# A change to a kernel

A Trainium2 kernel in raw Bass. Each change is traced through the code before it is run; then its result is given, and at the end why.

## The inputs

The reference program's inputs, by name, type and shape:

~~~text
x: float32 [8, 512, 256]
ctx_768: float32 [8, 1024, 192]
L0_xattn_w_q: float32 [256, 1024]
L0_xattn_w_kv: float32 [192, 2048]
L0_xattn_w_out: float32 [1024, 256]
L0_xattn_b_out: float32 [256]
L0_ffn_Wr: float32 [256, 8]
L0_ffn_br: float32 [8]
L0_ffn_W1: float32 [8, 256, 256]
L0_ffn_b1: float32 [8, 256]
L0_ffn_W2: float32 [8, 256, 256]
L0_ffn_b2: float32 [8, 256]
L1_xattn_q_w: float32 [256, 256]
L1_xattn_q_b: float32 [256]
L1_xattn_k_w: float32 [256, 192]
L1_xattn_k_b: float32 [256]
L1_xattn_v_w: float32 [256, 192]
L1_xattn_v_b: float32 [256]
L1_xattn_o_w: float32 [256, 256]
L1_xattn_o_b: float32 [256]
L1_ffn_W_in: float32 [256, 1024]
L1_ffn_b_in: float32 [1024]
L1_ffn_W_out: float32 [1024, 256]
L1_ffn_b_out: float32 [256]
~~~

## The kernel

This version passes the check below. Parts that the changes do not touch are left out, as marked.

~~~python
from contextlib import ExitStack
import concourse.bass as bass
from concourse import mybir
F32 = mybir.dt.float32
F32R = mybir.dt.float32r
I32 = mybir.dt.int32
U32 = mybir.dt.uint32
ALU = mybir.AluOpType
ACT = mybir.ActivationFunctionType
AX = mybir.AxisListType
P = 128
B, NQ, D = 8, 512, 256
NK, DC = 1024, 192
DC1 = DC - P
QT = NQ // P
KT = NK // P
DCH = D // P
EPS = 1e-5
# ... lines 19 to 25 stand in the diff
NG, GH = 4, 4
QD = 32
JQ = D // HD1
SCALE1 = HD1 ** -0.5
FF = 1024
FFT = FF // P
MAGIC = 12582912.0
TINY = 1e-8
GBLK = B * QT
class Pair:
    def __init__(self, b, p, half, parity):
        self.g = b * NP + p
        self.p = p
        self.set = parity
        self.loads = b * (NP // 2) + half + 1
def pair(b, p):
    return Pair(b, p, p // 2, p % 2)
def pair_in_loop(b, h, u):
    return Pair(b, 2 * h + 1 + u, h + (u + 1) // 2, (1 + u) % 2)
def normalise_rows(nc, dve, xb, stats, mv, veps, rstd, xn, s_ln, s_rstd, b, count):
    for qt in range(QT):
        nc.vector.bn_stats(stats[:, qt, :], xb[qt]).then_inc(s_ln, 1)
    dve.wait_ge(s_ln, 14 * b + 4)
    nc.vector.memset(veps[:], 0.0).then_inc(s_ln, 1)
    for qt in range(QT):
        nc.vector.bn_aggr(mv[:, qt, :], stats[:, qt, :]).then_inc(s_ln, 1)
    dve.wait_ge(s_ln, 14 * b + 9)
    nc.vector.tensor_scalar(veps[:], mv[:, :, 1], EPS, None, ALU.add).then_inc(s_ln, 1)
    dve.wait_ge(s_rstd, count)
    for qt in range(QT):
        nc.vector.tensor_scalar(xn[:, qt, :], xb[qt], mv[:, qt, 0:1], rstd[:, qt:qt + 1],
                                ALU.subtract, ALU.mult).then_inc(s_ln, 1)
def first_attention(nc, x_sb, ident, ones, mhalf, d):
    with ExitStack() as ctx:
        def sb(name, shape, dt=F32):
            return ctx.enter_context(nc.sbuf_tensor("a0_" + name, shape, dt))
        def psum(name, shape):
            return ctx.enter_context(nc.psum_tensor("a0_" + name, shape, F32))
        def sem(name):
            return ctx.enter_context(nc.semaphore("a0_" + name))
        ctxT = sb("ctxT", [P, 2, NK])
        wv = sb("wv", [P, 2, H0 * HD0])
        wq = sb("wq", [P, 2, DCH, P])
        wk = sb("wk", [P, 2, 2, P])
        wout = sb("wout", [P, NP, D])
        bout = sb("bout", [P, D])
        stats = sb("stats", [P, QT, 6])
        mv = sb("mv", [P, QT, 2])
        veps = sb("veps", [P, QT])
        rstd = sb("rstd", [P, QT])
        xn = sb("xn", [P, QT, D])
        xnT = sb("xnT", [P, DCH, NQ])
        v_all = sb("v_all", [P, KT, H0 * HD0])
        v_pair = sb("v_pair", [P, 2, KT, P])
        k_hh = sb("k_hh", [P, 2, 2, NK], F32R)
        k_lm = sb("k_lm", [P, 2, 2, NK], F32R)
# ... lines 82 to 91 stand in the diff
        ps_o = psum("o", [P, NQ])
        ps_x = psum("x", [P, NQ])
        s_const = sem("const")
        s_ctx = sem("ctx_loaded")
        s_w = [sem("w_loaded0"), sem("w_loaded1")]
        s_vp = [sem("v_pair0"), sem("v_pair1")]
        s_ln = sem("ln_steps")
        s_rstd = sem("rstd")
        s_bias = sem("bias_added")
        s_tr = sem("transposed")
        s_xnT = sem("xnT_ready")
        s_vps = sem("v_projected")
        s_va = sem("v_kept_by_act")
        s_vd = sem("v_kept_by_dve")
        s_kq = sem("kq_projected")
        s_hi = sem("kq_split_hi")
# ... lines 108 to 113 stand in the diff
        s_exp = sem("exp_done")
        s_pv = sem("pv_done")
        s_acc = sem("sums_added")
        s_sel = sem("selectors")
        s_oraw = sem("o_raw_kept")
        s_den = sem("den_done")
        s_rec = sem("recip_done")
        s_ot = sem("oT_ready")
        s_out = sem("out_projected")
        s_x = sem("x_updated")
        block = ctx.enter_context(nc.Block())
        @block.sync
        def _(sp):
            sp.dma_start(ident[:], d["ident"]).then_inc(s_const, 16)
            for b in range(B):
                sp.dma_start(x_sb[:, b * QT:(b + 1) * QT, :],
                             d["x"].rearrange("(t p) f -> p t f", p=P)[:, b * QT:(b + 1) * QT, :]
                             ).then_inc(s_const, 16)
            sp.dma_start(wv[:, 0, :], d["wv"][0:P, :]).then_inc(s_const, 16)
            sp.dma_start(wv[0:DC1, 1, :], d["wv"][P:DC, :]).then_inc(s_const, 16)
            sp.dma_start(wout[:], d["wout"].rearrange("(h p) f -> p h f", p=P)).then_inc(s_const, 16)
            sp.dma_start(bout[:], d["bout"]).then_inc(s_const, 16)
            def load_w(pr, col):
                u = pr.set
                sp.dma_start(wq[:, u], d["wq"][bass.ds(col, 1)].rearrange("a (c k) n -> k (a c) n", k=P)
                             ).then_inc(s_w[u], 16)
                sp.dma_start(wk[:, u, 0, :], d["wk"][bass.ds(col, 1), 0:P, :].rearrange("a k n -> k (a n)")
                             ).then_inc(s_w[u], 16)
                sp.dma_start(wk[0:DC1, u, 1, :],
                             d["wk"][bass.ds(col, 1), P:DC, :].rearrange("a k n -> k (a n)")
                             ).then_inc(s_w[u], 16)
# ... lines 145 to 161 stand in the diff
                load_next(pair(b, 1))
# ... lines 163 to 171 stand in the diff
                    keys = slice(n * 512, (n + 1) * 512)
# ... lines 173 to 196 stand in the diff
                                   ident[:], start=True, stop=True)
                mm.then_inc(s_mrow, 1)
# ... lines 199 to 207 stand in the diff
            def probs_v(pr, t):
                pe.wait_ge(s_exp, KT * pr.g + t + 1)
                for hd in range(2):
                    mm = pe.matmul(ps_o[hd * HD0:(hd + 1) * HD0, :],
                                   v_pair[:, pr.set, t, hd * HD0:(hd + 1) * HD0], prob[:, t % RING, hd, :],
# ... lines 213 to 305 stand in the diff
                u = nx.set
                act.wait_ge(s_kq, 3 * nx.g + 2)
                for hd in range(2):
                    rows = slice(hd * HD0, (hd + 1) * HD0)
                    nc.scalar.copy(k_hh[rows, u, hd, :], ps_m[rows, :, :].rearrange("p a n -> p (a n)")).then_inc(s_hi, 1)
# ... lines 311 to 357 stand in the diff
                    dve.wait_ge(s_hi, 8 * nx.g + 1 + hd)
                    rows = slice(hd * HD0, (hd + 1) * HD0)
                    nc.vector.tensor_tensor(k_lm[0:HD0, u, hd, :],
                                            ps_m[rows, :, :].rearrange("p a n -> p (a n)"),
                                            k_hh[rows, u, hd, :], ALU.subtract).then_inc(s_lo, 1)
                for hd in range(2):
                    dve.wait_ge(s_hi, 8 * nx.g + 3 + hd)
# ... lines 365 to 379 stand in the diff
                nc.vector.tensor_tensor(oT[:, pr.p, :] if isinstance(pr.p, int) else
                                        oT[:, bass.ds(pr.p, 1), :].rearrange("p a n -> p (a n)"),
                                        o_raw[:], recip[:], ALU.mult).then_inc(s_ot, 1)
# ... lines 383 to 452 stand in the diff
            return ctx.enter_context(nc.sbuf_tensor("e_" + name, shape, dt))
        def psum(name, shape):
            return ctx.enter_context(nc.psum_tensor("e_" + name, shape, F32))
        def sem(name):
            return ctx.enter_context(nc.semaphore("e_" + name))
        x8 = sb("x8", [B, D])
        st8 = sb("st8", [B, 6])
        mv8 = sb("mv8", [B, 2])
        ve8 = sb("ve8", [B, 1])
        rs8 = sb("rs8", [B, 1])
        xn8 = sb("xn8", [B, D])
        x8T = sb("x8T", [P, DCH, B])
        wr = sb("wr", [P, DCH, NE])
        br = sb("br", [B, NE])
        logits = sb("logits", [B, NE])
        top = sb("top", [B, 8])
        chosen = sb("chosen", [B, 8], U32)
        chosen_row = sb("chosen_row", [1, B * 8], U32)
        stats = sb("stats", [P, QT, 6])
        mv = sb("mv", [P, QT, 2])
        veps = sb("veps", [P, QT])
        rstd = sb("rstd", [P, QT])
        xn = sb("xn", [P, QT, D])
        xnT = sb("xnT", [P, DCH, B * NQ])
        w1 = sb("w1", [P, 2, 2, DCH, D])
# ... lines 478 to 482 left out
        ps_tr = psum("tr", [P, DCH, NQ])
        ps_h = psum("h", [P, 2, NQ])
        ps_y = psum("y", [P, QT, 512])
        s_const = sem("const")
# ... lines 487 to 491 left out
        s_ln = sem("ln_steps")
        s_rstd = sem("rstd")
        s_tr = sem("transposed")
        s_xnT = sem("xnT_ready")
# ... lines 496 to 500 left out
        s_x = sem("x_updated")
        block = ctx.enter_context(nc.Block())
        @block.sync
        def _(sp):
            sp.dma_start(wr[:], d["wr"].rearrange("(c k) n -> k c n", k=P)).then_inc(s_const, 16)
            sp.dma_start(br[:], d["br"]).then_inc(s_const, 16)
            sp.dma_start(x8[:], x_sb[0:1, 0:GBLK:QT, :]).then_inc(s_x8, 16)
# ... lines 508 to 510 left out
            with sp.Fori(0, B // 2) as i:
                for u in range(2):
                    sp.wait_ge(s_x, QT * (2 * i + u - 2) + 2 * QT)
                    for k in range(2):
                        e = sp.value_load(chosen_row[0:1, bass.ds((2 * i + u) * 8 + k, 1)],
                                          min_val=0, max_val=NE - 1)
                        one = bass.ds(e, 1)
# ... lines 518 to 526 left out
        def _(pe):
            pe.wait_ge(s_rt, 4)
            for c in range(DCH):
                mm = pe.transpose(ps_y[:, 0, c * B:(c + 1) * B], xn8[:, c * P:(c + 1) * P], ident[0:B, 0:B])
            mm.then_inc(s_re, 1)
            pe.wait_ge(s_rt, 5)
            pe.wait_ge(s_const, 32)
            for c in range(DCH):
                mm = pe.matmul(ps_y[0:B, 1, 0:NE], x8T[:, c, :], wr[:, c, :], start=(c == 0), stop=(c == DCH - 1))
            mm.then_inc(s_re, 1)
            with pe.Fori(0, B) as b:
                pe.wait_ge(s_ln, 14 * (b + 1))
                pe.wait_ge(s_xnT, b)
                for c in range(DCH):
                    for qt in range(QT):
                        mm = pe.transpose(ps_tr[:, c, qt * P:(qt + 1) * P], xn[:, qt, c * P:(c + 1) * P], ident[:])
                mm.then_inc(s_tr, 1)
            pe.wait_ge(s_rt, 8)
            with pe.Fori(0, B // 2) as i:
                for u in range(2):
                    b = 2 * i + u
                    pe.wait_ge(s_xnT, b + 1)
                    pe.wait_ge(s_w[u], 128 * (i + 1))
                    for k in range(2):
                        for ft in range(FT):
                            n = 2 * k + ft
                            pe.wait_ge(s_g, 4 * b + n - 1 if n > 0 else 4 * b)
                            for c in range(DCH):
# ... lines 555 to 559 left out
                    pe.wait_ge(s_x, QT * b)
# ... lines 561 to 566 left out
        def _(act):
            with act.Fori(0, B) as b:
                act.wait_ge(s_tr, b + 1)
                nc.scalar.copy(xnT[:, :, bass.ds(b * NQ, NQ)], ps_tr[:]).then_inc(s_xnT, 1)
# ... lines 571 to 581 left out
        def _(dve):
# ... lines 583 to 587 left out
            nc.vector.tensor_scalar(ve8[:], mv8[:, 1:2], EPS, None, ALU.add).then_inc(s_rt, 1)
# ... lines 589 to 594 left out
            dve.wait_ge(s_const, 32)
            nc.vector.tensor_tensor(logits[:], ps_y[0:B, 1, 0:NE], br[:], ALU.add).then_inc(s_rt, 1)
# ... lines 597 to 600 left out
            with dve.Fori(0, B) as b:
                xb = [x_sb[:, bass.ds(b * QT + qt, 1), :].rearrange("p a f -> p (a f)") for qt in range(QT)]
                dve.wait_ge(s_tr, b)
                normalise_rows(nc, dve, xb, stats, mv, veps, rstd, xn, s_ln, s_rstd, b, b + 1)
            with dve.Fori(0, B) as b:
                for qt in range(QT):
# ... lines 607 to 610 left out
                    nc.vector.scalar_tensor_tensor(xq, ps_y[:, qt, 0:D], 0.5, xq, ALU.mult, ALU.add
                                                   ).then_inc(s_x, 1)
        @block.gpsimd
        def _(pool):
            pool.wait_ge(s_rt, 3)
            nc.gpsimd.tensor_tensor(rs8[:], ve8[:], mhalf[0:B, 0:1], ALU.pow).then_inc(s_rp, 1)
            with pool.Fori(0, B) as b:
                pool.wait_ge(s_ln, 14 * b + 10)
                nc.gpsimd.tensor_tensor(rstd[:], veps[:], mhalf[:, 0:QT], ALU.pow).then_inc(s_rstd, 1)
            with pool.Fori(0, B // 2) as i:
                for u in range(2):
# ... lines 622 to 630 left out
                    xb = x_sb[:, bass.ds(b * QT, QT), :]
                    nc.gpsimd.tensor_tensor(xb, xb, bias[:].unsqueeze(1).to_broadcast([P, QT, D]),
                                            ALU.subtract).then_inc(s_bt, 1)
def second_attention(nc, x_sb, ident, mhalf, d, x_dram):
    with ExitStack() as ctx:
        def sb(name, shape, dt=F32):
            return ctx.enter_context(nc.sbuf_tensor("a1_" + name, shape, dt))
        def psum(name, shape):
            return ctx.enter_context(nc.psum_tensor("a1_" + name, shape, F32))
        def sem(name):
            return ctx.enter_context(nc.semaphore("a1_" + name))
        RB = 3
        ctxT = sb("ctxT", [P, 2, NK])
        wqp = sb("wqp", [P, DCH, NG, P])
        wvp = sb("wvp", [P, 2, NG, P])
        wv = sb("wv", [P, 2, D])
# ... lines 647 to 651 left out
        stats = sb("stats", [P, QT, 6])
        mv = sb("mv", [P, QT, 2])
        veps = sb("veps", [P, QT])
        rstd = sb("rstd", [P, QT])
        xn = sb("xn", [P, QT, D])
        xnT = sb("xnT", [P, DCH, NQ])
        v_all = sb("v_all", [P, KT, H1, QD])
# ... lines 659 to 664 left out
        prob = sb("prob", [P, RB, GH, NQ])
# ... lines 666 to 668 left out
        oT = sb("oT", [P, DCH, NQ])
        mhalfs = sb("mhalves", [P, 2, QT, GH, 2])
        mcol = sb("mcol", [P, 2, QT, GH])
        ps_t = [psum(f"t{i}", [P, 2, NQ]) for i in range(2)]
        ps_m = psum("m", [P, 2, 512])
        ps_o = psum("o", [P, NQ])
        ps_x = psum("x", [P, NQ])
        s_const = sem("const")
        s_ctx = sem("ctx_loaded")
        s_ln = sem("ln_steps")
        s_rstd = sem("rstd")
        s_bias = sem("bias_added")
        s_tr = sem("transposed")
        s_xnT = sem("xnT_ready")
        s_vps = sem("v_projected")
        s_vk = sem("v_kept")
        s_kq = sem("vq_projected")
        s_hi = sem("vq_split_hi")
        s_lo = sem("vq_split_lo")
        s_st = [sem("stacked0"), sem("stacked1")]
        s_sel = sem("selectors")
        s_mx = sem("max_scores")
        s_max = sem("max_taken")
        s_mc = sem("max_combined")
        s_mrow = sem("max_rows")
        s_mkept = sem("max_rows_kept")
        s_qk = sem("scores")
        s_exp = sem("exp_done")
        s_pv = sem("pv_done")
        s_oraw = sem("o_raw_kept")
        s_rec = sem("recip_done")
        s_on = sem("o_normalised")
        s_otr = sem("o_transposed")
        s_ot = sem("oT_ready")
        s_out = sem("out_projected")
        s_x = sem("x_updated")
# ... lines 705 to 743 left out
        def _(pe):
            def project(G, n):
                for k in range(2):
                    keys = slice(k * 512, (k + 1) * 512)
                    pe.matmul(ps_m[:, k, :], wvp[:, 0, n, :], ctxT[:, 0, keys], start=True, stop=False)
                    pe.matmul(ps_m[:, k, :], wvp[0:DC1, 1, n, :], ctxT[0:DC1, 1, keys],
                              start=False, stop=True).then_inc(s_kq, 1)
                pe.matmul(ps_x[:], wqp[:, 0, n, :], xnT[:, 0, :], start=True, stop=False)
                pe.matmul(ps_x[:], wqp[:, 1, n, :], xnT[:, 1, :], start=False, stop=True).then_inc(s_kq, 1)
            def max_scores(G, u, c):
# ... lines 754 to 763 left out
            def max_rows(G, u):
                pe.wait_ge(s_mc, G + 1)
                for qt in range(QT):
                    mm = pe.matmul(ps_x[3 * QD:3 * QD + GH, qt * P:(qt + 1) * P], mcol[:, u, qt, :], ident[:],
                                   start=True, stop=True)
                mm.then_inc(s_mrow, 1)
            def scores(G, u, t, j):
                keys = slice(t * P, (t + 1) * P)
                if t > 0:
                    pe.wait_ge(s_exp, 2 * KT * G + 2 * t + j - 1)
                for h in range(2):
                    mm = pe.matmul(ps_t[j][:, h, :], vs[:, u, 2 * j + h, keys], qs[:, u, 2 * j + h, :],
                                   start=True, stop=True)
                mm.then_inc(s_qk, 1)
            def probs_v(G, n, t):
                pe.wait_ge(s_exp, 2 * KT * G + 2 * t + 2)
                for h in range(GH):
                    mm = pe.matmul(ps_o[QD * h:QD * (h + 1), :], v_all[:, t, GH * n + h, :],
                                   prob[:, t % RB, h, :], start=(t == 0), stop=(t == KT - 1))
                mm.then_inc(s_pv, 1)
            def attend(b, n, loads):
# ... lines 785 to 844 left out
        def _(act):
            def exps(G, t, j):
# ... lines 847 to 849 left out
                else:
                    last = max(s for s in range(KT) if s % RB == t)
# ... lines 852 to 854 left out
            def split_high(b, n):
                G, u = NG * b + n, n % 2
                act.wait_ge(s_st[u], STACK * (2 * b + n // 2))
                act.wait_ge(s_kq, 3 * G + 2)
                nc.scalar.activation(vh[:, u, :], ps_m[:].rearrange("p a n -> p (a n)"), ACT.Identity,
                                     bias=bvp[:, n:n + 1]).then_inc(s_hi, 1)
                act.wait_ge(s_kq, 3 * G + 3)
                nc.scalar.activation(qh[:, u, :], ps_x[:], ACT.Identity, bias=bqp[:, n:n + 1]).then_inc(s_hi, 1)
            def keep_max_rows(G, u):
                act.wait_ge(s_mrow, G + 1)
                nc.scalar.copy(qs[3 * QD:3 * QD + GH, u, :, :],
                               ps_x[3 * QD:3 * QD + GH, :].unsqueeze(1).to_broadcast([GH, GH, NQ])
                               ).then_inc(s_mkept, 1)
            act.wait_ge(s_const, 16 * NCONST)
            act.wait_ge(s_sel, 2 * GH + 5)
            with act.Fori(0, B) as b:
# ... lines 871 to 876 left out
                for n in range(NG):
                    G = NG * b + n
# ... lines 879 to 888 left out
        def _(dve):
            def split_low(b, n):
                G, u = NG * b + n, n % 2
                dve.wait_ge(s_st[u], STACK * (2 * b + n // 2))
                dve.wait_ge(s_hi, 2 * G + 1)
                nc.vector.scalar_tensor_tensor(vl[:, u, :], ps_m[:].rearrange("p a n -> p (a n)"),
                                               bvp[:, n:n + 1], vh[:, u, :], ALU.add, ALU.subtract
                                               ).then_inc(s_lo, 1)
                dve.wait_ge(s_hi, 2 * G + 2)
                nc.vector.scalar_tensor_tensor(ql[:, u, :], ps_x[:], bqp[:, n:n + 1], qh[:, u, :],
                                               ALU.add, ALU.subtract).then_inc(s_lo, 1)
            def take_max(G, u, c):
                qt, h, k = c // (2 * GH), c // 2 % GH, c % 2
                dve.wait_ge(s_mx, CMB * G + c + 1)
                nc.vector.tensor_reduce(mhalfs[:, u, qt, h, k:k + 1], ps_m[:, k, :], AX.X, ALU.max
                                        ).then_inc(s_max, 1)
# ... lines 905 to 908 left out
            def keep_o(G, n):
                dve.wait_ge(s_pv, KT * (G + 1) + RB)
                dve.wait_ge(s_on, G)
                nc.vector.transpose(o_rows[:].rearrange("p j f -> p (j f)"), ps_o[:]).then_inc(s_oraw, 1)
                dve.wait_ge(s_oraw, G + 1)
                nc.vector.reciprocal(recip[:], o_rows[:, :, HD1]).then_inc(s_rec, 1)
                dve.wait_ge(s_rec, G + 1)
                nc.vector.tensor_tensor(o_n[:, n, :].rearrange("p (j f) -> p j f", j=JQ), o_rows[:, :, 0:HD1],
                                        recip[:].unsqueeze(2).to_broadcast([P, JQ, HD1]), ALU.mult
                                        ).then_inc(s_on, 1)
# ... lines 919 to 928 left out
            with dve.Fori(0, B) as b:
# ... lines 930 to 940 left out
                for n in range(NG):
                    G = NG * b + n
# ... lines 943 to 974 left out
def quantised_layer(nc, ident, ones, mhalf, d, x_dram, out):
    x_view = x_dram.rearrange("(t p) f -> p t f", p=P)
    out_view = out.rearrange("(t p) f -> p t f", p=P)
    with ExitStack() as ctx:
        def sb(name, shape, dt=F32, to=ctx):
            return to.enter_context(nc.sbuf_tensor("f_" + name, shape, dt))
        def psum(name, shape, to=ctx):
            return to.enter_context(nc.psum_tensor("f_" + name, shape, F32))
        def sem(name):
            return ctx.enter_context(nc.semaphore("f_" + name))
        hid = sb("hid", [P, FFT, B * NQ])
        wout = sb("wout", [P, FFT, D])
# ... lines 987 to 1027 left out
            xnT = sb("xnT", [P, DCH, B * NQ], to=ab)
# ... lines 1029 to 1031 left out
                xn = sb("xn", [P, QT, D], to=a)
                stats = sb("stats", [P, QT, 6], to=a)
                mv = sb("mv", [P, QT, 2], to=a)
                veps = sb("veps", [P, QT], to=a)
                rstd = sb("rstd", [P, QT], to=a)
# ... lines 1037 to 1045 left out
                s_rstd = sem("rstd")
# ... lines 1047 to 1185 left out
        s_hi = sem("h_int_steps")
# ... lines 1187 to 1249 left out
def build(nc, d, out, phases=4):
    with ExitStack() as ctx:
        def sb(name, shape, to=ctx):
            return to.enter_context(nc.sbuf_tensor(name, shape, F32))
        ident = sb("ident", [P, P])
# ... lines 1255 to 1264 left out
            x_sb = sb("x_sb", [P, GBLK, D], resident)
# ... lines 1266 to 1322 left out
~~~

## The check

Each version is built for the chip and then run in the instruction-level simulator with its race detector on. The run must end, and the outputs must be finite and agree with the reference within bounds. A version can fail by a data race, a semaphore race, a deadlock, NaN or inf, wrong values, a read of memory that it has not written, or a refusal by the build. The simulator fills memory that was never written with NaN and refuses most reads of bytes that still belong to an earlier tile.

## Change 1, to the kernel above

~~~diff
--- before.py
+++ after.py
@@ -19,7 +19,8 @@
 H0, HD0 = 16, 64
 NP = H0 // 2
 SCALE0 = HD0 ** -0.5
-RING = 3
+MS = 4 * QT
+RING = 4
 NE = 8
 FT = D // P
 H1, HD1 = 16, 16
@@ -82,10 +83,11 @@
         q_hl = sb("q_hl", [P, 2, 2, NQ], F32R)
         q_hm = sb("q_hm", [P, 2, 2, NQ], F32R)
         prob = sb("prob", [P, RING, 2, NQ])
-        psum_acc = sb("prob_sum", [P, 2, NQ])
+        prob_sum = sb("prob_sum", [P, 2, 2, NQ])
         o_raw = sb("o_raw", [P, NQ])
         recip = sb("recip", [P, NQ])
         oT = sb("oT", [P, NP, NQ])
+        mhalves = sb("mhalves", [P, QT, 2, 2])
         mcol = sb("mcol", [P, 2, QT, 2])
         ps_t = [psum(f"t{i}", [P, 2, NQ]) for i in range(2)]
         ps_m = psum("m", [P, 2, 512])
@@ -108,6 +110,7 @@
         s_lo = sem("kq_split_lo")
         s_mx = sem("max_scores")
         s_max = sem("max_taken")
+        s_mcol = sem("max_of_halves")
         s_mrow = sem("max_rows")
         s_mkept = sem("max_rows_kept")
         s_qk = sem("scores")
@@ -145,17 +148,16 @@
             def load_next(nx):
                 sp.wait_ge(s_kq, 3 * nx.g - 3)
                 load_w(nx, nx.p)
-                sp.wait_ge(s_pv, KT * (nx.g - 1) + RING)
+                sp.wait_ge(s_pv, KT * nx.g)
                 sp.dma_start(v_pair[:, nx.set], v_all[:, :, bass.ds(nx.p * P, P)]).then_inc(s_vp[nx.set], 16)
-            with sp.Fori(0, B) as b:
-                first = pair(b, 0)
-                sp.wait_ge(s_kq, 3 * NP * b)
+            def load_batch(b):
                 sp.dma_start(ctxT[:, 0, :], d["ctxT"][bass.ds(b, 1), 0:P, :].rearrange("a k n -> k (a n)")
                              ).then_inc(s_ctx, 16)
                 sp.dma_start(ctxT[0:DC1, 1, :],
                              d["ctxT"][bass.ds(b, 1), P:DC, :].rearrange("a k n -> k (a n)")
                              ).then_inc(s_ctx, 16)
-                load_w(first, 0)
+                load_w(pair(b, 0), 0)
+            def batch(b, last):
                 sp.wait_ge(s_va, KT // 2 * (b + 1))
                 sp.wait_ge(s_vd, KT // 2 * (b + 1))
                 sp.dma_start(v_pair[:, 0], v_all[:, :, 0:P]).then_inc(s_vp[0], 16)
@@ -163,9 +165,23 @@
                 with sp.Fori(0, NP // 2 - 1) as h:
                     load_next(pair_in_loop(b, h, 1))
                     load_next(pair_in_loop(b, h, 2))
+                if not last:
+                    sp.wait_ge(s_kq, 3 * NP * (b + 1))
+                    load_batch(b + 1)
+            load_batch(0)
+            with sp.Fori(0, B - 1) as b:
+                batch(b, False)
+            batch(B - 1, True)
         @block.tensor
         def _(pe):
-            def project(g, pr):
+            def turn_queries(b):
+                pe.wait_ge(s_ln, 14 * (b + 1))
+                for c in range(DCH):
+                    for qt in range(QT):
+                        mm = pe.transpose(ps_m[:, c, qt * P:(qt + 1) * P], xn[:, qt, c * P:(c + 1) * P],
+                                          ident[:])
+                mm.then_inc(s_tr, 1)
+            def project(pr, before):
                 pe.wait_ge(s_w[pr.set], 48 * pr.loads)
                 u = pr.set
                 for n in range(2):
@@ -173,24 +189,22 @@
                     pe.matmul(ps_m[:, n, :], wk[:, u, 0, :], ctxT[:, 0, keys], start=True, stop=False)
                     pe.matmul(ps_m[:, n, :], wk[0:DC1, u, 1, :], ctxT[0:DC1, 1, keys],
                               start=False, stop=True).then_inc(s_kq, 1)
+                if before is not None:
+                    pe.wait_ge(s_rec, before.g + 1)
                 pe.matmul(ps_x[:], wq[:, u, 0, :], xnT[:, 0, :], start=True, stop=False)
                 pe.matmul(ps_x[:], wq[:, u, 1, :], xnT[:, 1, :], start=False, stop=True).then_inc(s_kq, 1)
             def max_scores(pr, c):
-                qt, hd = c // 2, c % 2
+                qt, hd, n = c // 4, c // 2 % 2, c % 2
                 u = pr.set
                 if c == 0:
                     pe.wait_ge(s_lo, 4 * pr.g + 2)
                     pe.wait_ge(s_hi, 8 * pr.g + 4)
-                else:
-                    pe.wait_ge(s_max, 8 * pr.g + c)
-                if c == 1:
-                    pe.wait_ge(s_hi, 8 * pr.g + 6)
-                for n in range(2):
-                    mm = pe.matmul(ps_m[:, n, :], q_hl[0:HD0, u, hd, qt * P:(qt + 1) * P],
-                                   k_hh[0:HD0, u, hd, n * 512:(n + 1) * 512], start=True, stop=True)
-                mm.then_inc(s_mx, 1)
+                elif c >= 2:
+                    pe.wait_ge(s_max, MS * pr.g + c - 1)
+                pe.matmul(ps_m[:, n, :], q_hl[0:HD0, u, hd, qt * P:(qt + 1) * P],
+                          k_hh[0:HD0, u, hd, n * 512:(n + 1) * 512], start=True, stop=True).then_inc(s_mx, 1)
             def max_rows(pr):
-                pe.wait_ge(s_max, 8 * pr.g + 8)
+                pe.wait_ge(s_mcol, pr.g + 1)
                 pe.wait_ge(s_lo, 4 * pr.g + 4)
                 for qt in range(QT):
                     mm = pe.matmul(ps_x[HD0:HD0 + 2, qt * P:(qt + 1) * P], mcol[:, pr.set, qt, :],
@@ -199,9 +213,16 @@
             def scores(pr, t):
                 u = pr.set
                 keys = slice(t * P, (t + 1) * P)
+                if t == 0:
+                    pe.wait_ge(s_hi, 8 * pr.g + 8)
+                if t >= 2:
+                    pe.wait_ge(s_exp, KT * pr.g + t - 1)
                 for hd in range(2):
                     pe.matmul(ps_t[t % 2][:, hd, :], k_hh[:, u, hd, keys], q_hl[:, u, hd, :],
                               start=True, stop=False)
+                for hd in range(2):
+                    if t == 0:
+                        pe.wait_ge(s_mkept, 2 * pr.g + 1 + hd)
                     mm = pe.matmul(ps_t[t % 2][:, hd, :], k_lm[0:HD0 + 2, u, hd, keys],
                                    q_hm[0:HD0 + 2, u, hd, :], start=False, stop=True)
                 mm.then_inc(s_qk, 1)
@@ -213,93 +234,100 @@
                                    start=(t == 0), stop=(t == KT - 1))
                 mm.then_inc(s_pv, 1)
             def denominators(pr):
-                pe.wait_ge(s_acc, (KT - 1) * (pr.g + 1) + 2)
+                pe.wait_ge(s_acc, (KT - 1) * (pr.g + 2))
                 for hd in range(2):
                     mm = pe.matmul(ps_x[hd * HD0:(hd + 1) * HD0, :], ones[:, 0:HD0],
-                                   psum_acc[:, hd, :], start=True, stop=True)
+                                   prob_sum[:, pr.set, hd, :], start=True, stop=True)
                 mm.then_inc(s_den, 1)
-            def attend(pr, before, nx):
-                pe.wait_ge(s_hi, 8 * pr.g + 8)
-                pe.wait_ge(s_mkept, 2 * pr.g + 2)
-                combos = {3: [0], 4: [1], 5: [2, 3], 6: [4, 5], 7: [6, 7]}
-                for t in range(KT):
-                    scores(pr, t)
-                    if t == 0 and nx is not None:
-                        project(pr.g, nx)
-                    if t == 1:
-                        pe.wait_ge(s_vp[pr.set], 16 * pr.loads)
-                        pe.wait_ge(s_oraw, pr.g)
-                    if t == 3 and before is not None:
-                        if nx is not None:
-                            pe.wait_ge(s_lo, 4 * nx.g + 4)
-                        denominators(before)
-                    if t >= 1:
-                        probs_v(pr, t - 1)
+            def attend(pr, before, nx, turned=None):
+                steps = {2: range(0, 1), 3: range(1, 4), 4: range(4, 8), 5: range(8, 12), 6: range(12, 16)}
+                scores(pr, 0)
+                if turned is not None:
+                    turn_queries(turned)
+                scores(pr, 1)
+                if before is not None:
+                    denominators(before)
+                if turned is not None:
+                    pe.wait_ge(s_xnT, turned + 1)
+                    pe.wait_ge(s_ctx, 32 * (turned + 1))
+                if nx is not None:
+                    project(nx, before)
+                pe.wait_ge(s_vp[pr.set], 16 * pr.loads)
+                pe.wait_ge(s_oraw, pr.g)
+                for t in range(1, KT):
+                    probs_v(pr, t - 1)
+                    if t + 1 < KT:
+                        scores(pr, t + 1)
                     if nx is not None:
-                        for c in combos.get(t, []):
+                        for c in steps.get(t, []):
                             max_scores(nx, c)
                 probs_v(pr, KT - 1)
                 if nx is not None:
-                    if before is not None:
-                        pe.wait_ge(s_rec, before.g + 1)
                     max_rows(nx)
-            pe.sem_inc(s_pv, RING)
-            pe.wait_ge(s_const, 16 * (B + 5))
-            pe.wait_ge(s_sel, 4)
-            with pe.Fori(0, B) as b:
-                pe.wait_ge(s_ln, 14 * (b + 1))
-                for c in range(DCH):
-                    for qt in range(QT):
-                        mm = pe.transpose(ps_t[0][:, c, qt * P:(qt + 1) * P], xn[:, qt, c * P:(c + 1) * P],
-                                          ident[:])
-                mm.then_inc(s_tr, 1)
-                pe.wait_ge(s_xnT, b + 1)
-                pe.wait_ge(s_ctx, 32 * (b + 1))
-                first = pair(b, 0)
-                project(first.g, first)
-                for t in range(KT):
-                    if t >= 2:
-                        s = s_va if t % 2 == 0 else s_vd
-                        pe.wait_ge(s, KT // 2 * b + t // 2)
-                    for n in range(2):
-                        cols = slice(n * 512, (n + 1) * 512)
-                        pe.matmul(ps_t[t % 2][:, n, :], ctxT[:, 0, t * P:(t + 1) * P], wv[:, 0, cols],
-                                  start=True, stop=False)
-                        mm = pe.matmul(ps_t[t % 2][:, n, :], ctxT[0:DC1, 1, t * P:(t + 1) * P],
-                                       wv[0:DC1, 1, cols], start=False, stop=True)
-                    mm.then_inc(s_vps, 1)
-                    if t >= 2:
-                        max_scores(first, t - 2)
-                max_scores(first, 6)
-                max_scores(first, 7)
-                max_rows(first)
+            def project_v(b, t):
+                if t >= 2:
+                    pe.wait_ge(s_va if t % 2 == 0 else s_vd, KT // 2 * b + t // 2)
+                for n in range(2):
+                    cols = slice(n * 512, (n + 1) * 512)
+                    pe.matmul(ps_t[t % 2][:, n, :], ctxT[:, 0, t * P:(t + 1) * P], wv[:, 0, cols],
+                              start=True, stop=False)
+                    mm = pe.matmul(ps_t[t % 2][:, n, :], ctxT[0:DC1, 1, t * P:(t + 1) * P],
+                                   wv[0:DC1, 1, cols], start=False, stop=True)
+                mm.then_inc(s_vps, 1)
+            def project_out(b):
+                pe.wait_ge(s_ot, NP * (b + 1))
+                for qt in range(QT):
+                    bank = ps_o[:] if qt < 2 else ps_m[:, 0, :]
+                    for hp in range(NP):
+                        mm = pe.matmul(bank[:, qt % 2 * D:(qt % 2 + 1) * D], oT[:, hp, qt * P:(qt + 1) * P],
+                                       wout[:, hp, :], start=(hp == 0), stop=(hp == NP - 1))
+                    mm.then_inc(s_out, 1)
+                pe.wait_ge(s_x, QT * (b + 1))
+            def batch(b, last):
                 pe.wait_ge(s_va, KT // 2 * (b + 1))
                 pe.wait_ge(s_vd, KT // 2 * (b + 1))
-                attend(first, None, pair(b, 1))
+                attend(pair(b, 0), None, pair(b, 1))
                 with pe.Fori(0, NP // 2 - 1) as h:
                     for u in range(2):
                         attend(pair_in_loop(b, h, u), pair_in_loop(b, h, u - 1), pair_in_loop(b, h, u + 1))
-                attend(pair(b, NP - 1), pair(b, NP - 2), None)
-                pe.wait_ge(s_rec, NP * b + NP - 1)
-                denominators(pair(b, NP - 1))
-                pe.wait_ge(s_ot, NP * (b + 1))
-                for qt in range(QT):
-                    for hp in range(NP):
-                        mm = pe.matmul(ps_t[qt // 2][:, qt % 2, 0:D], oT[:, hp, qt * P:(qt + 1) * P],
-                                       wout[:, hp, :], start=(hp == 0), stop=(hp == NP - 1))
-                    mm.then_inc(s_out, 1)
-                pe.wait_ge(s_x, QT * (b + 1))
+                if last:
+                    attend(pair(b, NP - 1), pair(b, NP - 2), None)
+                    pe.wait_ge(s_rec, NP * b + NP - 1)
+                    denominators(pair(b, NP - 1))
+                else:
+                    attend(pair(b, NP - 1), pair(b, NP - 2), pair(b + 1, 0), turned=b + 1)
+                    for t in range(KT):
+                        if t == 2:
+                            pe.wait_ge(s_mkept, 2 * NP * (b + 1) + 2)
+                            denominators(pair(b, NP - 1))
+                        project_v(b + 1, t)
+                project_out(b)
+            pe.sem_inc(s_pv, KT)
+            pe.sem_inc(s_den, 2)
+            pe.wait_ge(s_const, 16 * (B + 5))
+            pe.wait_ge(s_sel, 4)
+            turn_queries(0)
+            pe.wait_ge(s_xnT, 1)
+            pe.wait_ge(s_ctx, 32)
+            first = pair(0, 0)
+            project(first, None)
+            for t in range(KT):
+                project_v(0, t)
+                if t >= 1:
+                    max_scores(first, 2 * t - 2)
+                    max_scores(first, 2 * t - 1)
+            max_scores(first, MS - 2)
+            max_scores(first, MS - 1)
+            max_rows(first)
+            with pe.Fori(0, B - 1) as b:
+                batch(b, False)
+            batch(B - 1, True)
         @block.scalar
         def _(act):
             def exps(pr, t):
                 act.wait_ge(s_qk, KT * pr.g + t + 1)
-                if t >= RING:
-                    act.wait_ge(s_pv, KT * pr.g + t - RING + 1 + RING)
-                    act.wait_ge(s_acc, (KT - 1) * pr.g + max(t - RING, 1) + 2)
-                else:
-                    last = max(s for s in range(KT) if s % RING == t)
-                    act.wait_ge(s_pv, KT * pr.g - KT + last + 1 + RING)
-                    act.wait_ge(s_acc, (KT - 1) * pr.g - (KT - 1) + last + 2)
+                act.wait_ge(s_pv, KT * (pr.g + 1) + t - RING + 1)
+                act.wait_ge(s_acc, (KT - 1) * (pr.g + 1) + (max(t - RING, 1) if t >= RING else t - RING + 1))
                 nc.scalar.activation(prob[:, t % RING], ps_t[t % 2][:, :, :], ACT.Exp,
                                      scale=SCALE0).then_inc(s_exp, 1)
             def split_high(nx):
@@ -311,47 +339,70 @@
                 act.wait_ge(s_kq, 3 * nx.g + 3)
                 for hd in range(2):
                     nc.scalar.copy(q_hl[0:HD0, u, hd, :], ps_x[hd * HD0:(hd + 1) * HD0, :]).then_inc(s_hi, 1)
-            def stack_high(nx):
+            def stack_k_high(nx, hd):
                 u = nx.set
-                act.wait_ge(s_hi, 8 * nx.g + 4)
-                for hd in range(2):
-                    nc.scalar.copy(k_hh[(1 - hd) * HD0:(2 - hd) * HD0, u, hd, :],
-                                   k_hh[hd * HD0:(hd + 1) * HD0, u, hd, :]).then_inc(s_hi, 1)
-                for hd in range(2):
-                    nc.scalar.copy(q_hm[0:HD0, u, hd, :], q_hl[0:HD0, u, hd, :]).then_inc(s_hi, 1)
+                act.wait_ge(s_hi, 8 * nx.g + 1 + hd)
+                nc.scalar.copy(k_hh[(1 - hd) * HD0:(2 - hd) * HD0, u, hd, :],
+                               k_hh[hd * HD0:(hd + 1) * HD0, u, hd, :]).then_inc(s_hi, 1)
+            def stack_q_high(nx, hd):
+                u = nx.set
+                act.wait_ge(s_hi, 8 * nx.g + 3 + hd)
+                nc.scalar.copy(q_hm[0:HD0, u, hd, :], q_hl[0:HD0, u, hd, :]).then_inc(s_hi, 1)
             def keep_max_rows(nx):
                 act.wait_ge(s_mrow, nx.g + 1)
                 for hd in range(2):
                     nc.scalar.copy(q_hm[HD0:HD0 + 2, nx.set, hd, :], ps_x[HD0:HD0 + 2, :]).then_inc(s_mkept, 1)
-            def attend(pr, nx):
+            def attend(pr, nx, turned=None):
                 for t in range(KT):
                     exps(pr, t)
-                    if nx is not None and t == 0:
+                    if nx is None:
+                        continue
+                    if t == 0 and turned is not None:
+                        keep_turned(turned)
+                    if t == 1:
                         split_high(nx)
-                    if nx is not None and t == 1:
-                        stack_high(nx)
+                    if t in (3, 4):
+                        stack_k_high(nx, t - 3)
+                    if t in (5, 6):
+                        stack_q_high(nx, t - 5)
                 if nx is not None:
                     keep_max_rows(nx)
-            with act.Fori(0, B) as b:
+            def keep_turned(b):
                 act.wait_ge(s_tr, b + 1)
-                nc.scalar.copy(xnT[:], ps_t[0][:]).then_inc(s_xnT, 1)
-                first = pair(b, 0)
-                split_high(first)
-                stack_high(first)
-                for t in range(0, KT, 2):
-                    act.wait_ge(s_vps, KT * b + t + 1)
-                    if t == 0:
-                        act.wait_ge(s_vp[0], 16 * (NP // 2) * b)
-                        act.wait_ge(s_vp[1], 16 * (NP // 2) * b)
-                    nc.scalar.copy(v_all[:, t, :], ps_t[0][:].rearrange("p a n -> p (a n)")).then_inc(s_va, 1)
-                keep_max_rows(first)
-                attend(first, pair(b, 1))
+                nc.scalar.copy(xnT[:], ps_m[:]).then_inc(s_xnT, 1)
+            def keep_v(b, t):
+                act.wait_ge(s_vps, KT * b + t + 1)
+                nc.scalar.copy(v_all[:, t, :], ps_t[0][:].rearrange("p a n -> p (a n)")).then_inc(s_va, 1)
+            def batch(b, last):
+                attend(pair(b, 0), pair(b, 1))
                 with act.Fori(0, NP // 2 - 1) as h:
                     for u in range(2):
                         attend(pair_in_loop(b, h, u), pair_in_loop(b, h, u + 1))
-                attend(pair(b, NP - 1), None)
+                if last:
+                    attend(pair(b, NP - 1), None)
+                else:
+                    attend(pair(b, NP - 1), pair(b + 1, 0), turned=b + 1)
+                    act.wait_ge(s_vp[0], 16 * (NP // 2) * (b + 1))
+                    act.wait_ge(s_vp[1], 16 * (NP // 2) * (b + 1))
+                    for t in range(0, KT, 2):
+                        keep_v(b + 1, t)
+            keep_turned(0)
+            first = pair(0, 0)
+            split_high(first)
+            for hd in range(2):
+                stack_k_high(first, hd)
+            for hd in range(2):
+                stack_q_high(first, hd)
+            for t in range(0, KT, 2):
+                keep_v(0, t)
+            keep_max_rows(first)
+            with act.Fori(0, B - 1) as b:
+                batch(b, False)
+            batch(B - 1, True)
         @block.vector
         def _(dve):
+            def rows_of(b):
+                return [x_sb[:, bass.ds(b * QT + qt, 1), :].rearrange("p a f -> p (a f)") for qt in range(QT)]
             def split_low(nx):
                 u = nx.set
                 for hd in range(2):
@@ -365,15 +416,19 @@
                     nc.vector.tensor_tensor(q_hl[HD0:P, u, hd, :], ps_x[hd * HD0:(hd + 1) * HD0, :],
                                             q_hl[0:HD0, u, hd, :], ALU.subtract).then_inc(s_lo, 1)
             def take_max(nx, c):
-                dve.wait_ge(s_mx, 8 * nx.g + c + 1)
-                nc.vector.tensor_reduce(mcol[:, nx.set, c // 2, c % 2:c % 2 + 1], ps_m[:, :, :],
-                                        AX.XY, ALU.max).then_inc(s_max, 1)
+                dve.wait_ge(s_mx, MS * nx.g + c + 1)
+                qt, hd, n = c // 4, c // 2 % 2, c % 2
+                nc.vector.tensor_reduce(mhalves[:, qt, hd, n:n + 1], ps_m[:, n, :],
+                                        AX.X, ALU.max).then_inc(s_max, 1)
+            def join_max(nx):
+                dve.wait_ge(s_max, MS * (nx.g + 1))
+                nc.vector.tensor_reduce(mcol[:, nx.set], mhalves[:], AX.X, ALU.max).then_inc(s_mcol, 1)
             def keep_o(pr):
-                dve.wait_ge(s_pv, KT * (pr.g + 1) + RING)
+                dve.wait_ge(s_pv, KT * (pr.g + 2))
                 dve.wait_ge(s_ot, pr.g)
                 nc.vector.tensor_copy(o_raw[:], ps_o[:]).then_inc(s_oraw, 1)
             def normalise(pr):
-                dve.wait_ge(s_den, pr.g + 1)
+                dve.wait_ge(s_den, pr.g + 3)
                 nc.vector.reciprocal(recip[:], ps_x[:]).then_inc(s_rec, 1)
                 dve.wait_ge(s_rec, pr.g + 1)
                 dve.wait_ge(s_oraw, pr.g + 1)
@@ -383,70 +438,97 @@
             def attend(before, nx):
                 if before is not None:
                     keep_o(before)
+                    normalise(before)
                 if nx is not None:
                     split_low(nx)
-                if before is not None:
-                    normalise(before)
-                if nx is not None:
-                    for c in range(8):
+                    for c in range(MS):
                         take_max(nx, c)
+                    join_max(nx)
+            def keep_v(b, t):
+                dve.wait_ge(s_vps, KT * b + t + 1)
+                nc.vector.tensor_copy(v_all[:, t, :], ps_t[1][:].rearrange("p a n -> p (a n)")
+                                      ).then_inc(s_vd, 1)
+            def batch(b, last):
+                if not last:
+                    dve.wait_ge(s_tr, b + 1)
+                    normalise_rows(nc, dve, rows_of(b + 1), stats, mv, veps, rstd, xn, s_ln, s_rstd,
+                                   b + 1, b + 2)
+                attend(None, pair(b, 1))
+                with dve.Fori(0, NP // 2 - 1) as h:
+                    attend(pair_in_loop(b, h, -1), pair_in_loop(b, h, 1))
+                    attend(pair_in_loop(b, h, 0), pair_in_loop(b, h, 2))
+                attend(pair(b, NP - 2), None if last else pair(b + 1, 0))
+                keep_o(pair(b, NP - 1))
+                if not last:
+                    dve.wait_ge(s_vp[0], 16 * (NP // 2) * (b + 1))
+                    dve.wait_ge(s_vp[1], 16 * (NP // 2) * (b + 1))
+                    keep_v(b + 1, 1)
+                normalise(pair(b, NP - 1))
+                if not last:
+                    for t in range(3, KT, 2):
+                        keep_v(b + 1, t)
+                dve.wait_ge(s_bias, b + 1)
+                xb = rows_of(b)
+                for qt in range(QT):
+                    dve.wait_ge(s_out, QT * b + qt + 1)
+                    bank = ps_o[:] if qt < 2 else ps_m[:, 0, :]
+                    nc.vector.tensor_tensor(xb[qt], bank[:, qt % 2 * D:(qt % 2 + 1) * D], xb[qt],
+                                            ALU.add).then_inc(s_x, 1)
             dve.wait_ge(s_const, 16 * (B + 5))
             for hd in range(2):
                 for u in range(2):
                     nc.vector.tensor_scalar(k_lm[HD0:HD0 + 2, u, hd, :],
                                             ident[HD0:HD0 + 2, HD0 + hd:HD0 + hd + 1].to_broadcast([2, NK]),
                                             -1.0, None, ALU.mult).then_inc(s_sel, 1)
-            with dve.Fori(0, B) as b:
-                xb = [x_sb[:, bass.ds(b * QT + qt, 1), :].rearrange("p a f -> p (a f)") for qt in range(QT)]
-                normalise_rows(nc, dve, xb, stats, mv, veps, rstd, xn, s_ln, s_rstd, b, b + 1)
-                first = pair(b, 0)
-                split_low(first)
-                for t in range(KT):
-                    if t % 2:
-                        dve.wait_ge(s_vps, KT * b + t + 1)
-                        if t == 1:
-                            dve.wait_ge(s_vp[0], 16 * (NP // 2) * b)
-                            dve.wait_ge(s_vp[1], 16 * (NP // 2) * b)
-                        nc.vector.tensor_copy(v_all[:, t, :], ps_t[1][:].rearrange("p a n -> p (a n)")
-                                              ).then_inc(s_vd, 1)
-                    if t >= 2:
-                        take_max(first, t - 2)
-                take_max(first, 6)
-                take_max(first, 7)
-                attend(None, pair(b, 1))
-                with dve.Fori(0, NP // 2 - 1) as h:
-                    attend(pair_in_loop(b, h, -1), pair_in_loop(b, h, 1))
-                    attend(pair_in_loop(b, h, 0), pair_in_loop(b, h, 2))
-                attend(pair(b, NP - 2), None)
-                keep_o(pair(b, NP - 1))
-                normalise(pair(b, NP - 1))
-                for qt in range(QT):
-                    dve.wait_ge(s_out, QT * b + qt + 1)
-                    if qt == 0:
-                        dve.wait_ge(s_bias, b + 1)
-                    nc.vector.tensor_tensor(xb[qt], ps_t[qt // 2][:, qt % 2, 0:D], xb[qt],
-                                            ALU.add).then_inc(s_x, 1)
+            normalise_rows(nc, dve, rows_of(0), stats, mv, veps, rstd, xn, s_ln, s_rstd, 0, 1)
+            first = pair(0, 0)
+            split_low(first)
+            for t in range(KT):
+                if t % 2:
+                    keep_v(0, t)
+                if t >= 1:
+                    take_max(first, 2 * t - 2)
+                    take_max(first, 2 * t - 1)
+            take_max(first, MS - 2)
+            take_max(first, MS - 1)
+            join_max(first)
+            with dve.Fori(0, B - 1) as b:
+                batch(b, False)
+            batch(B - 1, True)
         @block.gpsimd
         def _(pool):
-            pool.sem_inc(s_acc, 2)
-            pool.wait_ge(s_const, 16 * (B + 5))
-            with pool.Fori(0, B) as b:
+            def rstd_of(b):
                 pool.wait_ge(s_ln, 14 * b + 10)
                 nc.gpsimd.tensor_tensor(rstd[:], veps[:], mhalf[:, 0:QT], ALU.pow).then_inc(s_rstd, 1)
+            def add_bias(b):
                 pool.wait_ge(s_ln, 14 * b + 14)
                 xb = x_sb[:, bass.ds(b * QT, QT), :]
                 nc.gpsimd.tensor_tensor(xb, xb, bout[:].unsqueeze(1).to_broadcast([P, QT, D]),
                                         ALU.add).then_inc(s_bias, 1)
-                with pool.Fori(0, NP) as p:
-                    g = b * NP + p
-                    for t in range(1, KT):
-                        pool.wait_ge(s_exp, KT * g + t + 1)
-                        if t == 1:
-                            pool.wait_ge(s_den, g)
-                        else:
-                            pool.wait_ge(s_acc, (KT - 1) * g + t + 1)
-                        nc.gpsimd.tensor_tensor(psum_acc[:], prob[:, (t - 1) % RING] if t == 1 else psum_acc[:],
-                                                prob[:, t % RING], ALU.add).then_inc(s_acc, 1)
+            def add_probs(g, u):
+                acc = prob_sum[:, u]
+                for t in range(1, KT):
+                    pool.wait_ge(s_exp, KT * g + t + 1)
+                    if t == 1:
+                        pool.wait_ge(s_den, g + 1)
+                    else:
+                        pool.wait_ge(s_acc, (KT - 1) * (g + 1) + t - 1)
+                    nc.gpsimd.tensor_tensor(acc, prob[:, (t - 1) % RING] if t == 1 else acc,
+                                            prob[:, t % RING], ALU.add).then_inc(s_acc, 1)
+            def batch(b, last):
+                if not last:
+                    rstd_of(b + 1)
+                    add_bias(b + 1)
+                with pool.Fori(0, NP // 2) as h:
+                    for u in range(2):
+                        add_probs(b * NP + 2 * h + u, u)
+            pool.sem_inc(s_acc, KT - 1)
+            pool.wait_ge(s_const, 16 * (B + 5))
+            rstd_of(0)
+            add_bias(0)
+            with pool.Fori(0, B - 1) as b:
+                batch(b, False)
+            batch(B - 1, True)
 def experts(nc, x_sb, ident, mhalf, d):
     with ExitStack() as ctx:
         def sb(name, shape, dt=F32):
~~~

### Trace

Step 1. Hunks in order.
- Constants: MS = 16, RING 3→4.
- Buffers: `prob` gets 4 slots, `prob_sum` gets 2 sets, `mhalves` is new. Semaphore `s_mcol` is new.
- Sync: `load_batch` and `batch`; the `s_pv` wait is now `KT * nx.g`.
- PE: `turn_queries` goes through ps_m. `project` waits on s_rec. `max_scores` goes half by half. `scores` gains its own waits and a split hd loop. `denominators`, `attend`, `project_v` and `project_out` change, the last now on ps_o and ps_m.
- ACT: the `exps` counts change, and `stack_high` is split and moved to t = 3..6.
- DVE: `take_max`, `join_max`, `keep_v` and `batch` change, and the normalising of b+1 moves early.
- Pool: two accumulators, s_acc seeded with 7. PE seeds s_pv with 8 and s_den with 2.

Step 2. Space, in bytes per partition.
- x_sb 32768; ident and ones about 1024 (ones taken as [P,P]); ctxT 8192; wv 8192; wq and wk 4096; wout 8192; bout 1024; small statistics 160; xn and xnT 8192.
- v_all 32768; v_pair 8192; k_hh and k_lm 32768; q_hl and q_hm 16384; prob 16384; prob_sum 8192; o_raw and recip 4096; oT 16384; mhalves and mcol 128.
- The total is 207136 against about 212,800 usable, so about 5,700 remain. The shapes at lines 1255 to 1264 are not printed. The printed buffers fit.
- PSUM: 4 + 2 + 1 + 1 = 8 banks.

Step 3. Are the ring counts right with RING = 4?
- For t = 5, g = 0, `s_pv` needs 8 + 5 - 3 = 10, which is the seed 8 plus steps 0 and 1. Slot 1 was read by step 1.
- For t = 0, g = 1, it needs 16 - 3 = 13, so pair 0 steps 0..4 are done. Slot 0 was last read by step 4.
- s_acc for t = 0, g = 1 is 14 - 3 = 11, the seed 7 plus adds 1..4. For t = 4 it is 7(g+1) + 1, and add 1 reads slot 0.
- The formulas agree with the readers.

Step 4. `prob_sum` and s_den. Pool at t = 1 waits for g + 1. With seed 2 that means denominators of pairs up to g-2 are done, which is the last user of set u. `denominators` waits for 7(g+2), seed plus 7(g+1) adds. `normalise` waits for g + 3. These close.

Step 5. Sync. `KT * nx.g` with seed 8 means pairs up to g-2 are finished, so v_pair[set] is free. `load_batch(b+1)` follows s_kq ≥ 24(b+1), which covers every reader of ctxT for batch b and pair 6's use of wq set 0. v_all is rewritten only after both s_vp semaphores reach 64(b+1). No cycle appears: project of pair (b+1,0) in attend(7) needs a load that waits only for project of pair 7 in attend(6).

Step 6. `turn_queries(b+1)` writes ps_m after pair 7's maxima, because `max_rows` waited on s_mcol. xnT was last read earlier on PE, and s_tr orders the ACT copy. xn is rewritten by DVE after s_tr ≥ b+1. Statistics counts: s_ln 14(b+2) and s_rstd b+2 match.

Step 7. ps_x. `denominators(before)` follows `s_mkept` 2g+2 from `scores(pr, 0)`. The query projection follows s_rec. At the batch tail PE waits for s_mkept 16(b+1)+2 before the denominators of pair 7, and project_out's s_ot wait covers its reciprocal.

Step 8. What did `max_scores` lose? The removed lines are `if c == 1: pe.wait_ge(s_hi, 8 * pr.g + 6)`.
- The head was c % 2, so that wait stood before the first read for head 1.
- Now hd = c // 2 % 2, so head 1 first appears at c = 2, reading `k_hh[0:HD0, u, hd, ...]`.
- `split_high` writes head 1 only at rows 64:128. Rows 0:64 of head 1 come from `stack_k_high(nx, 1)`, which is increment 8g+6.
- PE now waits for only s_lo ≥ 4g+2 and s_hi ≥ 8g+4 (c = 0) and s_max ≥ 16g+1 (c = 2).

Step 9. Does another wait cover it in `attend`? Take pr = pair 0, nx = pair 1 (g = 1, u = 1).
- ACT order: exps(0), exps(1), split_high, exps(2), exps(3), stack_k_high(1st head), exps(4), stack_k_high(2nd head).
- PE at t = 3: probs_v(2) waits s_exp ≥ 3, scores(4) waits s_exp ≥ 3, then c = 1, 2, 3. The strongest ACT fact is that exps(2) is finished.
- s_max ≥ 17 needs take_max(0), after split_low, whose waits reach only s_hi 8g+4 = 12.
- The stack is increment 14, and it sits behind exps(4), whose scores were issued just before c = 1. Nothing orders c = 2 with it. At t = 4, probs_v(3) and scores(5) prove only exps(3), so c = 6 and 7 are open as well.

Step 10. Is the prologue also exposed? There c = 2 follows `project_v(0, 2)`, which waits s_va ≥ 1. keep_v(0, 0) stands behind both stacks on ACT, a strict FIFO, so pair 0 is covered. Pair 1 is the first hit. Its rows `k_hh[0:64, 1, 1]` have no earlier writer in the printed lines, so an early read would find NaN; later pairs find the rows of pair g-2.

Step 11. Other maxima items. mhalves [P,4,2,2] reduced over X gives [P,4,2], which fits mcol. The steps sum to 1+3+4+4+4 = 16. c and c-2 share a bank, and the wait for c-1 takes covers it. The next pair's take_max follows PE's s_mcol wait.

Step 12. `project_out`: qt 0 and 1 share the ps_o bank in all quadrants, and qt 2 and 3 share ps_m bank 0. DVE starts on qt 0 at `s_out` QT*b+1 while PE writes qt 1 into the same bank. The old code gave each qt its own bank. The Trainium skill's PSUM page says a TensorE write and a VectorE read of one bank and quadrant collide even on disjoint columns. This is a second unordered pair, met only at the end of batch 0.

Step 13. Weighing. The k_hh race of step 9 comes first, in attend of pair 0, with ACT's write and PE's read unordered. An unwritten read or NaN is the side face of the same fault. The bank conflict of step 12 comes later. The forecast is a failure by data race.

Verdict before the run: it fails with a data race (chance of passing: 4 in 100).

### Result

The version read memory that it had not written, or went out of bounds.

~~~text
RuntimeError: Attempt to read data for sbuf tensor a0_k_hh (id: 24) accessed memory that's uninitialized
~~~

## Trying a fix

Step 8 found the fault and step 9 its order: a0_k_hh is the `k_hh` whose head-1 rows 0:64 `stack_k_high(nx, 1)` copies as s_hi increment 8g+6. At c = 2, `max_scores` reads them without that wait. The id 24 is only the tensor's label; pair 1's set is still unwritten.

~~~diff
--- before.py
+++ after.py
@@ -202,4 +202,6 @@
                 elif c >= 2:
                     pe.wait_ge(s_max, MS * pr.g + c - 1)
+                if c == 2:
+                    pe.wait_ge(s_hi, 8 * pr.g + 6)
                 pe.matmul(ps_m[:, n, :], q_hl[0:HD0, u, hd, qt * P:(qt + 1) * P],
                           k_hh[0:HD0, u, hd, n * 512:(n + 1) * 512], start=True, stop=True).then_inc(s_mx, 1)
~~~

The wait puts every head-1 read behind the second stack copy, since later chunks follow c = 2 on PE. It cannot deadlock: ACT reaches that copy after `exps(pr, 4)`, whose scores stand before c = 2 at t = 3, and its other counts need only earlier steps and adds. Pair 0 already meets the count. The main risk is the bank sharing of step 12 in `project_out`, a hazard on the chip that this check may or may not report. Chance of passing: 83 in 100.

The patched version failed with a data race.

~~~text
PsumBankConflict: PSUM bank conflict (core 0): DVE READ(a0_o) and the earlier PE WRITE(a0_o) both use PSUM bank 6, partitions 0-31, and nothing orders them: the earlier instruction is PE instruction #730 and engine DVE is only synchronized with PE instructions through #722. Two engines may not access one 2048-byte PSUM bank within the same 32-partition quadrant at the same time, reads included and whether or not their bytes overlap (here partitions 0-127 on PE and 0-127 on DVE): the bank is one single-ported RAM per partition and the hardware does not arbitrate. On trn2 the NEFF runs to completion and NRT reports TRAINIUM_NC_ERROR_TYPE_PSUM_COLLISION (NRT_EXEC_COMPLETED_WITH_ERR, code 1004), a colliding read can return corrupted data and a colliding Activation or DVE write is mostly dropped; measured for every pairing of a PE write, an Activation read or write and a DVE read or write in one block, clean across quadrants and across banks. Order the two with a semaphore wait, or put them on different banks. (neuron-cc's scheduler fences such pairs, in a pass concourse does not run; Til
~~~

### A second try, on top of the first

The first fault is gone: the run now stops at the PSUM conflict of step 12, which the read of `k_hh` had hidden. a0_o is `ps_o`, bank 6. Each `qt` of `project_out` takes NP = 8 matmuls; PE #722 fits the last of qt 0, and #730 the last of qt 1, eight later. DVE waits for `s_out` QT*b+1, thus only through #722, and reads the bank while PE writes its other columns. The change set this off by putting two `qt` in a bank. Partitions 0-31 are the quadrant named. A repair that keeps the shared banks can let both groups of a bank end before DVE's first read: counts QT*b+2 for qt 0 and 1, QT*b+4 for qt 2 and 3. One line on DVE also mends the same slip on `ps_m[:, 0, :]`, and keeps the new banks. The message is cut after "Til".

~~~diff
--- before.py
+++ after.py
@@ -473,5 +473,5 @@
                 xb = rows_of(b)
                 for qt in range(QT):
-                    dve.wait_ge(s_out, QT * b + qt + 1)
+                    dve.wait_ge(s_out, QT * b + qt // 2 * 2 + 2)
                     bank = ps_o[:] if qt < 2 else ps_m[:, 0, :]
                     nc.vector.tensor_tensor(xb[qt], bank[:, qt % 2 * D:(qt % 2 + 1) * D], xb[qt],
~~~

DVE reads `ps_o` only after qt 1 and `ps_m` bank 0 only after qt 3, so neither bank has a PE write in flight. PE waits for `s_x` only after all four groups, so the larger counts are always reached and no cycle arises. PE may still write `ps_m` while DVE reads `ps_o`, on different banks. Space is unchanged. What remains is the risk of a third fault in lines that are not printed or a later batch. Chance of passing: 88 in 100.

The patched version passed the check.

The pass confirms both waits together; no chip ran the patched version. The first try's "pair 1's set is still unwritten" is too wide: `split_high` had written head 1's rows 64:128 and head 0's rows 0:64; head 1's rows 0:64 were missing. Both faults are cured. PE now waits at c = 2 for a copy behind `exps(pr, 4)`, and DVE's `qt` 0 add no longer overlaps the `qt` 1 matmuls.

## Why change 1 failed

The rule comes from the code and the first message: a read has to be ordered after the instruction that writes those rows, here by its own wait or by other waits that together cover it, as for pair 0. Before the change, `if c == 1: pe.wait_ge(s_hi, 8 * pr.g + 6)` stood at the first head-1 read.

On a chip (not run) the engines synchronize only through semaphores, as the Trainium skill's overview says, so PE could take leftover or, in later pairs, stale keys for the maximum. That is a real hazard, though a shift common to numerator and denominator may cancel.

The second rule goes by bank and quadrant: each PE write into a bank and quadrant that DVE reads has to be ordered before or after that read, disjoint columns included. It comes from the second message and the skill's PSUM page. The old `ps_t[qt // 2][:, qt % 2, 0:D]` gave each `qt` a bank, so one increment per `qt` was enough.

The trace in hindsight. Steps 8 to 10 reached the cause. Step 13 failed by ranking "An unwritten read or NaN is the side face of the same fault" below a data race. It assumed, without checking, that the checker would report the missing order first.

Step 10 had found no earlier writer of `k_hh[0:64, 1, 1]`, step 9 had put the stack copy behind exps(4), so that PE's read was likely to run first, and the check names a read of unwritten memory as its own failure, so that failure deserved the first place.

Step 9 lists c = 6 and 7 as open at t = 4 but omits c = 10 and 11. At t = 5 `probs_v` proves only `exps(pr, 4)`, and the stack comes after it. The byte total and ring counts recount correctly.

Step 12's second fault, two quarters sharing a bank, was real: it stopped the second run once the first fault was cured. The patched version keeps the shared banks and raises DVE's `s_out` count instead.

To carry over. When a loop's index order changes which operand half is read first, find the writer and semaphore count of that half at its new first read, and replace any wait the old order carried, unless another wait already covers that read. If that half has no earlier writer at all and the read is likely to run before the unordered copy that fills it, as here with the copy behind `exps(pr, 4)`, forecast the uninitialized read ahead of the race. When outputs are packed into one PSUM bank, recount the reader's wait by bank and quadrant.
